# A change to a kernel

A Trainium2 kernel in Tile. Each change is traced through the code before it is run; then its result is given, and at the end why.

## The inputs

From the reference program:

~~~python
kernel_name = 'mk_prb_d1_jaxref_r2_d10c29'
_drawn_inputs = setup_inputs
def setup_inputs(seed: int=0):
    np.random.seed(seed)
    _w = jnp.asarray
    def _L0_attn_setup():
        import jax, jax.numpy as jnp
        import numpy as np
        B, S, D, H = (4, 1024, 512, 16)
        HD = D // H
        key = jax.random.key(seed)
        ks = jax.random.split(key, 5)
        s = 1.0 / np.sqrt(D)
        return {'x': jax.random.normal(ks[0], (B, S, D), dtype=jnp.float32), 'W_attn': jax.random.normal(ks[1], (D, 3 * D), dtype=jnp.float32) * s, 'b_attn': jnp.zeros((3 * D,), dtype=jnp.float32), 'W_proj': jax.random.normal(ks[2], (D, D), dtype=jnp.float32) * s, 'b_proj': jnp.zeros((D,), dtype=jnp.float32)}
    _L0_attn_in = _L0_attn_setup()
    def _L0_ffn_setup():
        import jax, jax.numpy as jnp
        import numpy as np
        BLOCK = 16
        _GRID = jnp.array([0.0, 0.5, 1.0, 1.5, 2.0, 3.0, 4.0, 6.0], dtype=jnp.float32)
        _MID = jnp.array([0.25, 0.75, 1.25, 1.75, 2.5, 3.5, 5.0], dtype=jnp.float32)
        def fp4_quant_dequant(x):
            shape = x.shape
            xb = x.reshape(shape[:-1] + (shape[-1] // BLOCK, BLOCK))
            scale = jnp.max(jnp.abs(xb), axis=-1, keepdims=True) / 6.0
            scale = jnp.maximum(scale, jnp.float32(1e-12))
            xn = xb / scale
            idx = jnp.searchsorted(_MID, jnp.abs(xn))
            q = _GRID[idx] * jnp.sign(xn) * scale
            return q.reshape(shape)
        def fp4_linear(x, w):
            xq = fp4_quant_dequant(x)
            wq = fp4_quant_dequant(w)
            return jnp.einsum('bsk,nk->bsn', xq, wq)
        key = jax.random.key(seed)
        k1, k2, k3, k4 = jax.random.split(key, 4)
        H, I = (512, 1408)
        x = jax.random.normal(k1, (4, 2048, H), dtype=jnp.float32)
        w_gate = jax.random.normal(k2, (I, H), dtype=jnp.float32) * 0.02
        w_up = jax.random.normal(k3, (I, H), dtype=jnp.float32) * 0.02
        w_down = jax.random.normal(k4, (H, I), dtype=jnp.float32) * 0.02
        return {'x': x, 'w_gate': w_gate, 'w_up': w_up, 'w_down': w_down}
    _L0_ffn_in = _L0_ffn_setup()
    _d = {'L0_attn_x': _L0_attn_in['x'], 'L0_attn_W_attn': _L0_attn_in['W_attn'], 'L0_attn_b_attn': _L0_attn_in['b_attn'], 'L0_attn_W_proj': _L0_attn_in['W_proj'], 'L0_attn_b_proj': _L0_attn_in['b_proj'], 'L0_ffn_w_gate': _L0_ffn_in['w_gate'], 'L0_ffn_w_up': _L0_ffn_in['w_up'], 'L0_ffn_w_down': _L0_ffn_in['w_down']}
    _x0 = _d['L0_attn_x']
    _d['L0_attn_x'] = jax.random.normal(jax.random.fold_in(jax.random.key(seed), 1), (8, 1024, 512), dtype=_x0.dtype)
    del _x0
    return _d
def setup_inputs(seed=0):
    import zlib
    import numpy as np
    out = dict(_drawn_inputs(seed))
    spreads = {'L0_attn_b_attn': (0.0, 0.1), 'L0_attn_b_proj': (0.0, 0.1)}
    factors = {}
    for name, (base, spread) in spreads.items():
        noise = np.random.default_rng([zlib.crc32(name.encode()), seed]).standard_normal(out[name].shape)
        drawn = base * np.exp(spread * noise) if base else spread * noise
        out[name] = jnp.asarray(drawn.astype(out[name].dtype))
    for name, factor in factors.items():
        out[name] = (out[name] * factor).astype(out[name].dtype)
    return out
~~~

## The kernel

This version passes the check below. Parts that the changes do not touch are left out, as marked.

~~~python
import itertools
from contextlib import ExitStack
import concourse.bass as bass
import concourse.tile as tile
from concourse import mybir
from concourse.masks import make_causal_mask, make_identity
from concourse._compat import with_exitstack
F32 = mybir.dt.float32
F32R = mybir.dt.float32r
BF16 = mybir.dt.bfloat16
I32 = mybir.dt.int32
AF = mybir.ActivationFunctionType
ALU = mybir.AluOpType
AX = mybir.AxisListType
PSUM = bass.MemoryType.PSUM
DRAM = bass.MemoryType.DRAM
P = 128
HEADS = 16
BLOCK = 16
EPS = 1e-5
MASKED = -1e30
@with_exitstack
# ... lines 23 to 34 left out
):
    nc = tc.nc
    B, S, D = x.shape
    I = w_gate.shape[0]
    HD = D // HEADS
    NC = D // P
    NI = I // P
    NT = S // P
    QT = 2
    QW = QT * P
    HPC = P // HD
    HU = 2
    NU = HEADS // HU
    assert NU == NT
    QG = 4
    W = QG * P
    AHEAD = 2 * NT
    LAG = 2
    LAST = NT + 2
    SOONER = 0.3
    QUEUE = 2.0
    LATE = 0.6
    SURE = 0.4
    SPREAD = 1.4
    HOP = 0.2
    TABLE = 1.3
    AHEAD_OF_OTHERS = 0.6
    SCALE = HD**-0.5
    CW = 4 * P
    chunks = [(c, min(CW, I - c)) for c in range(0, I, CW)]
    const = ctx.enter_context(tc.tile_pool(name="const", bufs=1))
    p1 = ctx.enter_context(tc.tile_pool(name="p1", bufs=1))
    p2 = ctx.enter_context(tc.tile_pool(name="p2", bufs=2))
    p3 = ctx.enter_context(tc.tile_pool(name="p3", bufs=3))
    p4 = ctx.enter_context(tc.tile_pool(name="p4", bufs=4))
    p5 = ctx.enter_context(tc.tile_pool(name="p5", bufs=5))
    p6 = ctx.enter_context(tc.tile_pool(name="p6", bufs=6))
    p8 = ctx.enter_context(tc.tile_pool(name="p8", bufs=8))
    dram = ctx.enter_context(tc.tile_pool(name="dram", bufs=6, space=DRAM))
    ps_g = ctx.enter_context(tc.tile_pool(name="ps_g", bufs=1, space=PSUM))
    ps_a = ctx.enter_context(tc.tile_pool(name="ps_a", bufs=1, space=PSUM))
    ident = const.tile([P, P], F32, name="ident")
    make_identity(nc, ident)
    mask = const.tile([P, P], F32, name="mask")
    make_causal_mask(nc, mask, mask_val=MASKED)
    power = const.tile([P, 1], F32, name="power")
    nc.gpsimd.memset(power, -0.5)
    pick_f = p2.tile([P, HPC, P], F32, name="full")
    pick = const.tile([P, HPC, P], F32R, name="pick")
# ... lines 84 to 87 left out
    zeros = p2.tile([P, W], F32, name="high")
    nc.gpsimd.memset(zeros, 0.0)
    shifts = []
    for k in range(2):
        sh = const.tile([P, W], F32R, name=f"shT{k}")
        nc.vector.tensor_copy(sh, zeros)
        shifts.append(sh)
    bqk = const.tile([P, 2, NC], F32, name="bqk")
    bv = const.tile([P, NC], F32, name="bv")
    bp = const.tile([P, D], F32, name="bp")
    wgT = const.tile([P, NC, I], F32, name="wgT")
    wuT = const.tile([P, NC, I], F32, name="wuT")
    wdT = const.tile([P, NI, D], F32, name="wdT")
    wa_in = w_attn.rearrange("(c p) f -> p c f", p=P)
    wp_in = w_proj.rearrange("(c p) f -> p c f", p=P)
    clock = [0.0]
    free = {"act": 0.0, "dve": 0.0, "pool": 0.0}
    table = [None]
    waiting_list = []
    def on(engine, us, after=0.0):
        free[engine] = max(free[engine], clock[0], after + HOP) + us
        return free[engine]
    def act(columns, after=0.0, function="other"):
        if function == "other":
            function = table[0]
        switch = TABLE if function != table[0] else 0.0
        table[0] = function
        return on("act", 0.17 + 0.00083 * columns + switch, after)
    def dve(us, after=0.0):
        return on("dve", us, after)
    def pool(us, after=0.0):
        return on("pool", us, after)
    class Later:
        def __init__(self, us, action):
            self.due, self.action = clock[0] + us, action
            waiting_list.append(self)
        def now(self):
            if self.action is not None:
                action, self.action = self.action, None
                action()
    def passed(us):
        end = clock[0] + us
        while True:
            due = [e for e in waiting_list if e.due <= end]
            if not due:
                break
            first = min(due, key=lambda e: e.due)
            waiting_list.remove(first)
            clock[0] = max(clock[0], first.due)
            first.now()
        clock[0] = end
    class Banks:
        def __init__(self):
            self.tiles = [ps_g.tile([P, W], F32, name=f"bank{k}") for k in range(6)]
            self.at = [0.0] * 6
            self.held = set()
        def when(self, count):
            return sorted(self.at)[count - 1] if count else 0.0
        def take(self):
            while len(self.held) == len(self.tiles):
                passed(0.2)
            k = min((k for k in range(len(self.tiles)) if k not in self.held), key=self.at.__getitem__)
            self.at[k] = float("inf")
            self.held.add(k)
            return k, self.tiles[k]
        def expect(self, k, time):
            self.at[k] = time
        def back(self, k, time):
            self.at[k] = time
            self.held.remove(k)
    banks = Banks()
    class Ring:
        def __init__(self, pool, name, src, count=None):
            self.pool, self.name, self.src, self.count = pool, name, src, count
            self.cols = itertools.cycle(range(0, src.shape[2], 2 * P))
            self.loaded, self.later = [], []
        def load_in(self, us):
            self.later.append(Later(us, self.load))
        def load(self):
            if self.count is not None:
                self.count -= 1
                if self.count < 0:
                    return
            col = next(self.cols)
            w = self.pool.tile([P, NC, 2 * P], F32, name=self.name)
            nc.sync.dma_start(out=w, in_=self.src[:, :, col : col + 2 * P])
            self.loaded.append(w)
        def take(self):
            while not self.loaded:
                self.later.pop(0).now()
            return self.loaded.pop(0)
    ring_a = Ring(p2, "wa", wa_in, B * NT // QT * 3 * D // (2 * P))
    ring_p = Ring(p1, "wp", wp_in)
    def load_biases():
        nc.sync.dma_start(out=bv, in_=b_attn[2 * D : 3 * D].rearrange("(c p) -> p c", p=P))
        nc.sync.dma_start(out=bp, in_=b_proj.partition_broadcast(P))
        wide = p1.tile([P, NC, P], F32, name="inv_y")
        nc.vector.tensor_copy(wide, bv.unsqueeze(2).broadcast_to([P, NC, P]))
        for half in range(2):
            wp = ring_p.take()
            k, bank = banks.take()
            pb = bank[:, : 2 * P]
            for c in range(NC):
                nc.tensor.matmul(pb, lhsT=wide[:, c, :], rhs=wp[:, c, :], start=(c == 0), stop=(c == NC - 1))
            cols = slice(half * 2 * P, (half + 1) * 2 * P)
            nc.vector.tensor_tensor(bp[:, cols], pb, bp[:, cols], ALU.add)
            ring_p.load()
            passed(1.8)
            banks.back(k, dve(0.4))
    running = []
    class Quantised:
        def __init__(self, src, w, xs, after=0.0):
            while len(running) > 1:
                running[0].done()
            running.append(self)
            self.out, self.end = xs, 0.0
            self.left = []
            start = max(0.0, after - clock[0])
            for wide, us, engine, action in self.operations(src, w, xs):
                us = us + wide * w / CW
                self.left.append(Later(start, lambda us=us, engine=engine, action=action: self.one(us, engine, action)))
                start += SPREAD * us
            self.expected = clock[0] + start
        def one(self, us, engine, action):
            action()
            self.end = on(engine, us, self.end)
        def ready(self):
            return self.expected if any(e.action for e in self.left) else self.end
        def wait(self):
            while self.ready() > clock[0] + 0.05:
                yield 0.0, self.ready(), 1
        def done(self):
            for entry in self.left:
                entry.now()
            if self in running:
                running.remove(self)
            return self.out
        def operations(self, src, w, xs):
            nb = w // BLOCK
            blocks = lambda a: a.rearrange("p (n e) -> p n e", e=BLOCK)
            spread = lambda a: a.unsqueeze(2).broadcast_to([P, nb, BLOCK])
            scale = p4.tile([P, CW // BLOCK], F32, name="scale")[:, :nb]
            inv = p4.tile([P, CW // BLOCK], F32, name="inv")[:, :nb]
            step = p2.tile([P, CW], F32, name="step")[:, :w]
            def scales():
                nc.vector.tensor_scalar(scale, scale, 1.0 / 6.0, 1e-12, ALU.mult, ALU.max)
                nc.vector.reciprocal(inv, scale)
                nc.vector.tensor_scalar_mul(inv, inv, 1.0 - 2.0**-24)
            def powers():
                nc.vector.tensor_scalar(
                    step.bitcast(I32), xs.bitcast(I32), 0x7F800000, None, ALU.bitwise_and
                )
                nc.vector.tensor_scalar(step, step, 1.0, 1.5 * 2.0**22, ALU.max, ALU.mult)
            return [
# ... lines 242 to 252 left out
                (0.7, 0.0, "dve", lambda: nc.vector.tensor_tensor(xs, xs, step, ALU.add)),
                (0.7, 0.0, "dve", lambda: nc.vector.tensor_tensor(xs, xs, step, ALU.subtract)),
                (0.7, 0.0, "dve", lambda: nc.vector.tensor_tensor(blocks(xs), blocks(xs), spread(scale), ALU.mult)),
            ]
    def transposed(dst, src, n):
        k, bank = banks.take()
        for i in range(n):
            nc.tensor.transpose(bank[:, i * P : (i + 1) * P], src[:, i * P : (i + 1) * P], ident)
        nc.scalar.copy(dst, bank[:, : n * P].rearrange("p (n e) -> p n e", e=P))
        end = act(n * P, clock[0] + 0.11 * n)
        banks.back(k, end)
        return end
    def weights_quantised():
        pieces = []
        for src, dst in ((w_gate, wgT), (w_up, wuT), (w_down, wdT)):
            rows, cols = src.shape
            for r in range(0, rows, P):
                for c in range(0, cols, CW):
                    pieces.append((src, dst, r, c, min(CW, cols - c)))
        def load(src, dst, r, c, w):
            raw = p3.tile([P, CW], F32, name="hid")[:, :w]
            nc.sync.dma_start(out=raw, in_=src[r : r + P, c : c + w])
            return raw
        loaded = [load(*piece) for piece in pieces[:3]]
        done = []
        yield 0.0, clock[0] + 4.0, 0
        for k, piece in enumerate(pieces):
            raw = loaded.pop(0)
            done.append((piece, Quantised(raw, piece[4], raw)))
            while len(done) > (1 if k + 1 < len(pieces) else 0):
                (_, dst, r, c, w), wq = done.pop(0)
                yield from wq.wait()
                transposed(dst[:, c // P : (c + w) // P, r : r + P], wq.done(), w // P)
                if len(pieces) > k + 2:
                    loaded.append(load(*pieces[k + 2]))
                yield 0.11 * w / P, 0.0, 0, 0.5
    def load_tokens(tl):
        tl.xt = p2.tile([P, D], F32, name="xt")
        nc.sync.dma_start(out=tl.xt, in_=x[tl.b, tl.t * P : (tl.t + 1) * P, :])
    def normed(tl):
        xt = tl.xt
        stats = p4.tile([P, 6], F32, name="stats")
        mv = p4.tile([P, 2], F32, name="mv")
        rstd = p4.tile([P, 1], F32, name="rstd")
        nc.vector.bn_stats(stats, xt)
        nc.vector.bn_aggr(mv, stats)
        nc.vector.tensor_scalar_add(rstd, mv[:, 1:2], EPS)
        nc.gpsimd.tensor_tensor(rstd, rstd, power, ALU.pow)
        yield 0.0, pool(0.6, dve(1.1)), 0
        nc.vector.tensor_scalar(xt, xt, mv[:, 0:1], rstd, ALU.subtract, ALU.mult)
        tl.ready = dve(0.57)
        tl.xn = dram.tile([P, D], F32, name="xn_kept", bufs=AHEAD + LAG + 4)
        tl.kept = Later(tl.ready - clock[0] + 0.5, lambda: nc.sync.dma_start(out=tl.xn, in_=xt))
    def prepare(tl):
        i = tl.t % QT
        if i == 0:
            tl.batch.xnT = p1.tile([P, NC, QW], F32, name="xnT")
        yield 0.0, tl.ready, 1
        end = transposed(tl.batch.xnT[:, :, i * P : (i + 1) * P], tl.xt, NC)
        yield 0.45, 0.0, 0
        tl.kept.now()
        if tl.n + 2 < N:
            load_tokens(tiles[tl.n + 2])
        if tl.n + 1 < N:
            yield from normed(tiles[tl.n + 1])
        if i == QT - 1:
            yield from project(tl.batch, tl.t // QT, end)
    stored = []
    def settle(entries):
        while entries:
            entries.pop(0).now()
    def quantised(tl):
        tl.kept.now()
        xs = p1.tile([P, CW], F32, name="xs")
        nc.sync.dma_start(out=xs, in_=tl.xn)
        yield 0.0, clock[0] + 5.0, 0
        xq = Quantised(xs, D, xs)
        yield from xq.wait()
        xqT = p3.tile([P, NC, P], F32, name="xqT")
        tl.there = transposed(xqT, xq.done(), NC)
        tl.xqT = xqT
        yield 0.45, 0.0, 0
    def project(batch, g, after):
        xnT = batch.xnT
        yield 0.0, after, 1
        for s in range(2):
            for f in range(0, NC, 2):
                wa = ring_a.take()
                k, bank = banks.take()
                pq = bank.rearrange("p (j t) -> p j t", j=2)
                for j in range(2):
                    for c in range(NC):
                        nc.tensor.matmul(
                            pq[:, j, :],
                            lhsT=wa[:, c, j * P : (j + 1) * P],
                            rhs=xnT[:, c, :],
                            start=(c == 0),
                            stop=(c == NC - 1),
                        )
                ring_a.load_in(3.44 + HOP)
                settle(stored)
                full = p2.tile([P, 2, QW], F32, name="full")
                for j in range(2):
                    nc.scalar.activation(
                        full[:, j, :],
                        pq[:, j, :],
                        AF.Identity,
                        bias=bqk[:, s, f + j : f + j + 1],
                        scale=SCALE if s == 0 else 1.0,
                    )
                    end = act(QW, clock[0] + 1.7 * (j + 1))
                banks.back(k, end)
                high = p2.tile([P, 2, QW], F32R, name="high")
                low = full.bitcast(F32R)
                def split(full=full, high=high, low=low):
                    nc.vector.tensor_copy(high, full)
                    nc.vector.tensor_tensor(low, full, high.bitcast(F32), ALU.subtract)
                    dve(1.15)
                def store(s=s, f=f, high=high, low=low):
                    for piece, part in ((0, high), (1, low)):
                        nc.sync.dma_start(
                            out=batch.qk[s, piece, f : f + 2, :, g * QW : (g + 1) * QW].rearrange("f p t -> p f t"),
                            in_=part.bitcast(F32),
                        )
                stored.append(Later(end - clock[0] - 0.3, split))
                stored.append(Later(end - clock[0] + 2.0, store))
                yield 3.44, 0.0, 1
        for f in range(0, NC, 2):
            wa = ring_a.take()
            k, bank = banks.take()
            pv = bank.rearrange("p (i t) -> p i t", i=QT)
            for i in range(QT):
                for c in range(NC):
                    nc.tensor.matmul(
                        pv[:, i, :],
                        lhsT=xnT[:, c, i * P : (i + 1) * P],
                        rhs=wa[:, c, :],
                        start=(c == 0),
                        stop=(c == NC - 1),
                    )
            ring_a.load_in(3.44 + HOP)
            settle(stored)
            v_out = p2.tile([P, QT, 2 * P], F32, name="full")
            nc.scalar.copy(v_out, pv)
            end = act(W, clock[0] + 3.44)
            banks.back(k, end)
            def store(f=f, v_out=v_out):
                nc.sync.dma_start(
                    out=batch.v[g * QT : (g + 1) * QT, :, f * P : (f + 2) * P].rearrange("t p e -> p t e"), in_=v_out
                )
            stored.append(Later(end - clock[0] + 0.5, store))
            yield 3.44, 0.0, 1
    def load_half(un, h):
        f, r0 = un.u * HU // HPC, un.u * HU % HPC
        for name, pool, s, pieces, lst in (("qs", p5, 0, (0, 0, 1, 1), un.qs), ("ks", p6, 1, (0, 1, 0, 1), un.ks)):
            tl = pool.tile([P, HU, W], F32R, name=name)
            for g, piece in enumerate(pieces):
                nc.sync.dma_start(
                    out=tl.bitcast(F32)[g * HD : (g + 1) * HD],
                    in_=un.batch.qk[s, piece, f, r0 * HD : (r0 + HU) * HD, h * W : (h + 1) * W].rearrange(
                        "(r d) t -> d r t", d=HD
                    ),
                )
            lst.append(tl)
    def load_values(un):
        for h in range(2):
            v = p4.tile([P, QG, HU * HD], F32, name="vs")
            cols = slice(un.u * HU * HD, (un.u + 1) * HU * HD)
            nc.sync.dma_start(
                out=v, in_=un.batch.v[h * QG : (h + 1) * QG, :, cols].rearrange("t p e -> p t e")
            )
            un.vs.append(v)
    def maxima(un):
        NK = QG * HU
        neg = p2.tile([P, 3, NK], F32, name="neg")
        sums = p2.tile([P, 3, NK], F32, name="row_sums")
        older = []
        def summed(bank, sc, n, kind, k, count):
            for j in range(count):
                part = sc[:, j * n : (j + 1) * n]
                nc.scalar.activation(
                    part,
                    part,
                    AF.Exp,
                    bias=neg[:, kind, k + j : k + j + 1],
# ... lines 438 to 482 left out
        least = p2.tile([P, NK], F32, name="least")
        nc.vector.tensor_tensor(least, neg[:, 1, :], neg[:, 2, :], ALU.min)
        gap = p2.tile([P, 2, NK], F32, name="gap")
        for part in range(2):
# ... lines 487 to 492 left out
        high = p2.tile([P, 2, NK], F32R, name="neg_high")
        stat = p2.tile([P, 3, 2, HU, QG], F32, name="stat")
# ... lines 495 to 504 left out
        statT = p2.tile([rows, P], F32, name="statT")
        nc.scalar.copy(statT, pt[:rows, :P])
        end = act(P, clock[0] + 0.15)
        banks.back(bank, end)
        def store():
            un.shift = dram.tile([2, 2, HU, W], F32, name="shift_kept")
            nc.sync.dma_start(
                out=un.shift.rearrange("e q r (i p) -> (e q r i) p", p=P), in_=statT[: 2 * 2 * NK, :]
            )
            nc.sync.dma_start(
                out=un.batch.inverses[un.u].rearrange("q r (i p) -> (q r i) p", p=P), in_=statT[2 * 2 * NK :, :]
            )
            Later(3.0, load)
        def load():
            un.shT = shifts[un.n % 2]
            for q in range(2):
                for r in range(HU):
                    row = (q * HU + r) * HD
                    nc.sync.dma_start(out=un.shT.bitcast(F32)[row : row + 2, :], in_=un.shift[:, q, r, :])
            un.ready = clock[0] + 4.0
        Later(end - clock[0] + 0.5, store)
        yield 0.15, 0.0, 0
    def weigh(un):
# ... lines 528 to 532 left out
        def loads(Q):
            if un.n + 2 < N:
                load_half(units[un.n + 2], Q)
            if un.n + 1 < N and Q == 0:
                load_values(units[un.n + 1])
        yield 0.0, un.ready, 2
        for Q in range(2):
            Later(1.0, lambda Q=Q: loads(Q))
            y = ps_a.tile([P, W], F32, name="y")
            last = (Q + 1) * QG - 1
            waiting = []
            def weighted():
                for j, r, pr, q0 in waiting:
                    h, jj = j // QG, j % QG
                    row = (j % 2 * HU + r) * HD
# ... lines 548 to 555 left out
                    )
                return 0.3 + (W - min(q0 for _, _, _, q0 in waiting)) * 0.0017
            ready = 0.0
            for j in range(last + 1):
# ... lines 560 to 562 left out
                for r in range(HU):
# ... lines 564 to 574 left out
                    pr = p8.tile([P, W], F32, name="pr")
# ... lines 576 to 593 left out
                    fresh.append((j, r, pr, 0 if j < 2 else q0))
                if j % 2 == 0 and waiting:
                    yield 2 * cost, max(ready, emptied), 0
                    yield weighted(), 0.0, 2
# ... lines 598 to 604 left out
            yu = p1.tile([P, W], F32, name="yu")
            nc.scalar.copy(yu, y)
            emptied = act(W, clock[0] + cost)
            def store(Q=Q, yu=yu):
                rows = slice(r0 * HD, (r0 + HU) * HD)
                for part in range(2):
                    nc.sync.dma_start(
                        out=un.batch.y[part, f, rows, Q * W : (Q + 1) * W],
                        in_=yu[part * HU * HD : (part + 1) * HU * HD, :],
                    )
                un.batch.units_done += Q
            Later(emptied - clock[0] + 0.5, store)
            yield cost, 0.0, 2
    def network(tiles):
        emptied = [0.0]
        def turn(job):
            yield from job.hq.wait()
            job.hqT = p2.tile([P, CW // P, P], F32, name="hqT")
            job.turned = transposed(job.hqT[:, : job.w // P, :], job.hq.done(), job.w // P)
            yield 0.11 * job.w / P, 0.0, 0
        def down(job):
            tl = job.tl
            yield 0.0, max(job.turned, emptied[0] if job.i0 == 0 else 0.0), 0
            if job.i0 == 0:
                tl.acc = ps_a.tile([P, D], F32, name="acc")
                tl.xr = p3.tile([P, D], F32, name="res")
                nc.sync.dma_start(out=tl.xr, in_=x[tl.b, tl.t * P : (tl.t + 1) * P, :])
                def with_bias():
                    nc.gpsimd.tensor_tensor(tl.xr, tl.xr, bp, ALU.add)
                    pool(1.35)
                tl.biased = Later(6.0, with_bias)
            for j in range(job.w // P):
# ... lines 637 to 640 left out
                if i == NI - 1:
# ... lines 642 to 645 left out
                    tl.part = dram.tile([P, D], F32, name="part_kept", bufs=NT + 10)
# ... lines 647 to 651 left out
        def product(job, wT):
# ... lines 653 to 657 left out
            for c in range(NC):
                nc.tensor.matmul(
# ... lines 660 to 662 left out
                    start=(c == 0),
                    stop=(c == NC - 1),
                )
                if c == 1:
                    yield 1.72 * job.w / CW, 0.0, 0
        def gated(job):
            job.hid = p3.tile([P, CW], F32, name="hid")[:, : job.w]
            nc.scalar.activation(job.hid, job.g, AF.Silu)
            job.gated = act(job.w, clock[0] + 1.72 * job.w / CW, "silu")
            banks.back(job.bank, job.gated)
        def hidden(job):
            nc.vector.tensor_tensor(job.hid, job.hid, job.g, ALU.mult)
            end = dve(0.7, max(job.gated, clock[0] + 1.72 * job.w / CW))
            banks.back(job.bank, end)
            job.hq = Quantised(job.hid, job.w, job.hid, end)
        def jobs():
            for tl in tiles:
                for i0, w in chunks:
                    yield Job(tl, i0, w)
        stream = jobs()
        older = []
        while True:
            pair = [job for job in (next(stream, None), next(stream, None)) if job is not None]
            if not pair and not older:
                return
            for job in pair:
                yield from product(job, wgT)
                if job is pair[-1]:
                    for each in pair:
                        gated(each)
                yield 1.72 * job.w / CW, 0.0, 0
            if older:
                yield from down(older[0])
            for k, job in enumerate(pair):
                yield from product(job, wuT)
                hidden(job)
                yield 1.72 * job.w / CW, 0.0, 0
                if k == 0 and older[1:]:
                    yield from turn(older[1])
            if older[1:]:
                if not pair:
                    yield from turn(older[1])
                yield from down(older[1])
            if pair:
                yield from turn(pair[0])
            older = pair
    resident = []
    def finish(tl):
        t = tl.t
        while tl.batch.units_done < NU or tl.stored is None:
            yield 0.0, clock[0] + 1.0, 0
        def load_part():
            tl.stored.now()
            part = p3.tile([P, D], F32, name="res")
            nc.sync.dma_start(out=part, in_=tl.part)
            return part
        cols = slice(t * P, (t + 1) * P)
        parts = []
        for part in range(2):
            yT = p1.tile([P, NC, P], F32, name=f"yT{part}")
            nc.sync.dma_start(out=yT, in_=tl.batch.y[part, :, :, cols].rearrange("f p t -> p f t"))
            parts.append(yT)
        yT, more = parts
        inv = p1.tile([P, NC, P], F32, name="inv_y")
        heads = tl.batch.inverses.rearrange("(f u) q r t -> q u r f t", u=HPC // HU)
        for r in range(HPC):
            nc.sync.dma_start(
                out=inv[r * HD : (r + 1) * HD],
                in_=heads[t // QG, r // HU, r % HU, :, t % QG * P : (t % QG + 1) * P].partition_broadcast(HD),
            )
        part = load_part()
        yield 0.0, clock[0] + 6.0, 0, 1.0
        nc.vector.tensor_tensor(yT, yT, more, ALU.add)
        nc.vector.tensor_tensor(yT, yT, inv, ALU.mult)
        yield 0.0, dve(1.5), 1, 1.0
        for half in range(2):
            k, bank = banks.take()
            po = bank[:, : 2 * P]
            cols = slice(half * 2 * P, (half + 1) * 2 * P)
            wp = resident[half] if resident else ring_p.take()
            for c in range(NC):
                nc.tensor.matmul(po, lhsT=yT[:, c, :], rhs=wp[:, c, :], start=(c == 0), stop=(c == NC - 1))
            if not resident:
                ring_p.load_in(1.72 + HOP)
            def add(part=part, cols=cols, po=po, k=k):
                nc.vector.tensor_tensor(part[:, cols], po, part[:, cols], ALU.add)
                banks.back(k, dve(0.42))
            added = Later(1.72 + HOP, add)
            yield 1.72, 0.0 if resident else clock[0] + 6.0, 1 - half
        def store():
            added.now()
            nc.sync.dma_start(out=out[tl.b, t * P : (t + 1) * P, :], in_=part)
        Later(2.0, store)
    class Batch:
        def __init__(self):
            self.qk = dram.tile([2, 2, NC, P, S], F32, name="qk_kept")
            self.v = dram.tile([NT, P, D], F32, name="v_kept")
            self.y = dram.tile([2, NC, P, S], F32, name="y_kept")
            self.inverses = dram.tile([NU, 2, HU, W], F32, name="inv_kept")
            self.units_done = 0
    class Job:
        def __init__(self, tl, i0, w):
            self.tl, self.i0, self.w = tl, i0, w
    class Tile:
        def __init__(self, n):
            self.n, self.b, self.t = n, n // NT, n % NT
            self.part, self.stored, self.xqT, self.ready = None, None, None, 0.0
    class Unit:
        def __init__(self, n):
            self.n, self.b, self.u = n, n // NU, n % NU
            self.qs, self.ks, self.vs, self.shT, self.ready = [], [], [], None, 0.0
        @property
        def batch(self):
            return batches[self.b]
    class Stream:
        def __init__(self, parts):
            self.parts, self.steps = iter(parts), iter(())
            self.at, self.ready, self.banks = 0.0, 0.0, 0
        def step(self):
            while True:
                said = next(self.steps, None)
                if said is not None:
                    break
                part = next(self.parts, None)
                if part is None:
                    return False
                self.steps, self.total, self.begin, self.length = part
                self.done = 0.0
                if self.begin > self.at:
                    self.at = self.begin
                    return True
            cost, self.ready, self.banks = said[:3]
            self.done += said[-1] if len(said) > 3 else cost
            self.at = self.begin + self.length * min(self.done / self.total, 1.0)
            passed(cost)
            return True
    def merge(live):
        start = lambda s: max(s.ready, banks.when(s.banks))
        while live:
            least = min(s.at for s in live)
            near = [s for s in live if s.at - least < AHEAD_OF_OTHERS]
            now = [s for s in near if start(s) <= clock[0] - SURE]
            now = now or [s for s in near if start(s) <= clock[0] + 0.05]
            if now:
                s = min(now, key=lambda s: s.at)
            else:
                s = min(near, key=start)
                if start(s) == float("inf"):
                    s = min(live, key=start)
                if start(s) > clock[0]:
                    passed(start(s) - clock[0])
            if not s.step():
                live.remove(s)
    def run(steps):
        merge([Stream([(steps, 1.0, 0.0, 1.0)])])
    def up_to(steps, total, over=[0.0]):
        total += over[0]
        spent = 0.0
        if steps in said_last:
            yield (0.0,) + said_last[steps]
        while spent < total:
            said = next(steps, None)
            if said is None:
                said_last.pop(steps, None)
                return
            said_last[steps] = said[1:3]
            spent += said[-1] if len(said) > 3 else said[0]
            yield said
        over[0] = total - spent
    said_last = {}
    N = B * NT
    PIECES = sum((w.shape[0] // P) * -(-w.shape[1] // CW) for w in (w_gate, w_up, w_down))
    EARLY = PIECES - 6
    tiles = [Tile(n) for n in range(N)]
    units = [Unit(n) for n in range(N)]
    batches = []
    units_begun = [-1]
    def begin(n):
        tl = tiles[n]
        if tl.t == 0:
            batches.append(Batch())
        tl.batch = batches[tl.b]
        return prepare(tl)
    with tc.manual_schedule(
        engines={
            mybir.EngineType.PE,
            mybir.EngineType.Activation,
            mybir.EngineType.DVE,
            mybir.EngineType.Pool,
            mybir.EngineType.SP,
        }
    ):
        load_tokens(tiles[0])
        load_tokens(tiles[1])
        nc.sync.dma_start(out=bqk, in_=b_attn[0 : 2 * D].rearrange("(s c p) -> p s c", p=P, c=NC))
        nc.vector.tensor_scalar_mul(bqk[:, 0, :], bqk[:, 0, :], SCALE)
        ring_a.load()
        ring_a.load()
        run(normed(tiles[0]))
        weights_steps = weights_quantised()
        part, late = EARLY * 0.25, [0.0]
        def prepared(first, last):
            return itertools.chain(*(begin(n) for n in range(first, last)))
        merge(
            [
                Stream([(prepared(0, NT), 10.8 * NT, 0.0, 1.0)]),
                Stream([(up_to(weights_steps, part, late), part, 0.0, 1.0)]),
            ]
        )
        settle(stored)
        ring_p.load()
        for n, h in ((0, 0), (0, 1), (1, 0), (1, 1)):
            load_half(units[n], h)
        load_values(units[0])
        net = network(tiles)
        TILE = sum(4 * 1.72 * w / CW + w / P * 0.97 for _, w in chunks)
        def first_maxima():
            yield 0.0, clock[0] + 6.0, 1
            yield from maxima(units[0])
        merge(
            [
                Stream([(prepared(NT, AHEAD), 10.8 * NT, 0.0, 1.0)]),
                Stream([(up_to(weights_steps, part, late), part, 0.0, 1.0)]),
                Stream([(first_maxima(), 6.0, 0.3, 0.7)]),
            ]
        )
        load_biases()
        def last_weights():
            for half in range(2):
                wp = p2.tile([P, NC, 2 * P], F32, name="wa")
                nc.sync.dma_start(out=wp, in_=wp_in[:, :, half * 2 * P : (half + 1) * 2 * P])
                resident.append(wp)
            yield 0.0, 0.0, 0
        def networks():
            yield weights_steps, (PIECES - EARLY) * 0.5, 0.0, LAG
            for n in range(N):
                yield up_to(net, TILE), TILE, n + LAG, 1.0
        def preparations():
            for n in range(AHEAD, N, QT):
                yield prepared(n, n + QT), 10.8 * QT, n - AHEAD, QT
            yield last_weights(), 1.0, N - AHEAD + 1, 0.0
        merge(
            [
                Stream((weigh(un), 17.5, un.n, 1.0) for un in units),
                Stream((maxima(un), 6.0, un.n - 1 - SOONER, 1.0) for un in units[1:]),
                Stream(networks()),
                Stream((quantised(tl), 0.45, tl.n + LAG - 1, 0.5) for tl in tiles),
                Stream(preparations()),
                Stream((finish(tl), 4.5, tl.n + LAST, 1.0) for tl in tiles),
            ]
        )
        passed(100.0)
_INS = [
    "L0_attn_x",
# ... lines 917 to 924 left out
_OUTS = [((8, 1024, 512), "float32")]
def kernel(**inputs):
    import numpy as _np
    import concourse.bacc as _bacc
    import concourse.tile as _tile
    from concourse import mybir as _mybir
    from concourse.bass_utils import run_bass_kernel_spmd as _run
    nc = _bacc.Bacc("TRN2", target_bir_lowering=False, num_devices=1)
    arrays, args = {}, []
    for name in _INS:
        a = _np.ascontiguousarray(inputs[name])
        arrays[f"in_{name}_dram"] = a
        args.append(nc.dram_tensor(f"in_{name}_dram", a.shape, _mybir.dt.from_np(a.dtype), kind="ExternalInput").ap())
    for i, (shape, dtype) in enumerate(_OUTS):
        dt = _mybir.dt.from_np(_np.dtype(dtype))
        args.append(nc.dram_tensor(f"out_{i}_dram", shape, dt, kind="ExternalOutput").ap())
# ... lines 941 to 946 left out
~~~

## The check

Each version is built for the chip and then run in the instruction-level simulator with its race detector on. The run must end, and the outputs must be finite and agree with the reference within bounds. A version can fail by a data race, a semaphore race, a deadlock, NaN or inf, wrong values, a read of memory that it has not written, or a refusal by the build. The simulator fills memory that was never written with NaN and refuses most reads of bytes that still belong to an earlier tile. Tile gives a tile its slot at its first write; tiles of one tag take their slots in the order in which the code first writes them, while other ready work may be reordered; a deadlock over slots is found when the kernel is built.

## Change 1, to the kernel above

~~~diff
--- before.py
+++ after.py
@@ -176,7 +176,7 @@
             while not self.loaded:
                 self.later.pop(0).now()
             return self.loaded.pop(0)
-    ring_a = Ring(p2, "wa", wa_in, B * NT // QT * 3 * D // (2 * P))
+    ring_a = Ring(p2, "wa", wa_in, (B * NT - AHEAD) // QT * 3 * D // (2 * P))
     ring_p = Ring(p1, "wp", wp_in)
     def load_biases():
         nc.sync.dma_start(out=bv, in_=b_attn[2 * D : 3 * D].rearrange("(c p) -> p c", p=P))
@@ -298,25 +298,31 @@
         nc.vector.bn_aggr(mv, stats)
         nc.vector.tensor_scalar_add(rstd, mv[:, 1:2], EPS)
         nc.gpsimd.tensor_tensor(rstd, rstd, power, ALU.pow)
-        yield 0.0, pool(0.6, dve(1.1)), 0
-        nc.vector.tensor_scalar(xt, xt, mv[:, 0:1], rstd, ALU.subtract, ALU.mult)
-        tl.ready = dve(0.57)
-        tl.xn = dram.tile([P, D], F32, name="xn_kept", bufs=AHEAD + LAG + 4)
-        tl.kept = Later(tl.ready - clock[0] + 0.5, lambda: nc.sync.dma_start(out=tl.xn, in_=xt))
-    def prepare(tl):
-        i = tl.t % QT
-        if i == 0:
-            tl.batch.xnT = p1.tile([P, NC, QW], F32, name="xnT")
-        yield 0.0, tl.ready, 1
-        end = transposed(tl.batch.xnT[:, :, i * P : (i + 1) * P], tl.xt, NC)
-        yield 0.45, 0.0, 0
-        tl.kept.now()
-        if tl.n + 2 < N:
-            load_tokens(tiles[tl.n + 2])
-        if tl.n + 1 < N:
-            yield from normed(tiles[tl.n + 1])
-        if i == QT - 1:
-            yield from project(tl.batch, tl.t // QT, end)
+        end = pool(0.6, dve(1.1))
+        def apply():
+            nc.vector.tensor_scalar(xt, xt, mv[:, 0:1], rstd, ALU.subtract, ALU.mult)
+            tl.ready = dve(0.57)
+            tl.xn = dram.tile([P, D], F32, name="xn_kept", bufs=AHEAD + LAG + 4)
+            tl.kept = Later(tl.ready - clock[0] + 0.5, lambda: nc.sync.dma_start(out=tl.xn, in_=xt))
+        tl.applied = Later(end - clock[0] + HOP, apply)
+    def prepare(n):
+        pair = tiles[n : n + QT]
+        if pair[0].t == 0:
+            batches.append(Batch())
+        batch = batches[pair[0].b]
+        xnT = p1.tile([P, NC, QW], F32, name="xnT")
+        for i, tl in enumerate(pair):
+            while tl.applied is None:
+                yield 0.0, clock[0] + 0.5, 0
+            tl.applied.now()
+            yield 0.0, tl.ready, 1
+            end = transposed(xnT[:, :, i * P : (i + 1) * P], tl.xt, NC)
+            yield 0.45, 0.0, 0
+            tl.kept.now()
+        for i, tl in enumerate(tiles[n + QT : n + 2 * QT]):
+            Later(0.5 + i, lambda tl=tl: load_tokens(tl))
+            Later(6.0 + 2 * i, lambda tl=tl: normed(tl))
+        yield from project(batch, xnT, pair[0].t // QT, end, n < AHEAD)
     stored = []
     def settle(entries):
         while entries:
@@ -332,24 +338,29 @@
         tl.there = transposed(xqT, xq.done(), NC)
         tl.xqT = xqT
         yield 0.45, 0.0, 0
-    def project(batch, g, after):
-        xnT = batch.xnT
+    resident_a = []
+    def project(batch, xnT, g, after, first):
         yield 0.0, after, 1
         for s in range(2):
             for f in range(0, NC, 2):
-                wa = ring_a.take()
+                if first:
+                    halves = [w[:, :, :] for w in resident_a[s * NC + f : s * NC + f + 2]]
+                else:
+                    wa = ring_a.take()
+                    halves = [wa[:, :, j * P : (j + 1) * P] for j in range(2)]
                 k, bank = banks.take()
                 pq = bank.rearrange("p (j t) -> p j t", j=2)
                 for j in range(2):
                     for c in range(NC):
                         nc.tensor.matmul(
                             pq[:, j, :],
-                            lhsT=wa[:, c, j * P : (j + 1) * P],
+                            lhsT=halves[j][:, c, :],
                             rhs=xnT[:, c, :],
                             start=(c == 0),
                             stop=(c == NC - 1),
                         )
-                ring_a.load_in(3.44 + HOP)
+                if not first:
+                    ring_a.load_in(3.44 + HOP)
                 settle(stored)
                 full = p2.tile([P, 2, QW], F32, name="full")
                 for j in range(2):
@@ -378,7 +389,7 @@
                 stored.append(Later(end - clock[0] + 2.0, store))
                 yield 3.44, 0.0, 1
         for f in range(0, NC, 2):
-            wa = ring_a.take()
+            wa = resident_a[2 * NC + f // 2] if first else ring_a.take()
             k, bank = banks.take()
             pv = bank.rearrange("p (i t) -> p i t", i=QT)
             for i in range(QT):
@@ -390,7 +401,8 @@
                         start=(c == 0),
                         stop=(c == NC - 1),
                     )
-            ring_a.load_in(3.44 + HOP)
+            if not first:
+                ring_a.load_in(3.44 + HOP)
             settle(stored)
             v_out = p2.tile([P, QT, 2 * P], F32, name="full")
             nc.scalar.copy(v_out, pv)
@@ -707,31 +719,42 @@
                 yield from turn(pair[0])
             older = pair
     resident = []
-    def finish(tl):
+    def fetch(tl):
         t = tl.t
-        while tl.batch.units_done < NU or tl.stored is None:
-            yield 0.0, clock[0] + 1.0, 0
-        def load_part():
-            tl.stored.now()
+        cols = slice(t * P, (t + 1) * P)
+        if tl.b == B - 1:
+            both = p6.tile([P, 2, NC, P], F32, name="ks")
+            parts = [both[:, part] for part in range(2)]
+            more = p5.tile([P, 2, NC, P], F32, name="qs")
+            inv, part = more[:, 0], more[:, 1].rearrange("p c t -> p (c t)")
+        else:
+            parts = [p1.tile([P, NC, P], F32, name=f"yT{part}") for part in range(2)]
+            inv = p1.tile([P, NC, P], F32, name="inv_y")
             part = p3.tile([P, D], F32, name="res")
-            nc.sync.dma_start(out=part, in_=tl.part)
-            return part
-        cols = slice(t * P, (t + 1) * P)
-        parts = []
-        for part in range(2):
-            yT = p1.tile([P, NC, P], F32, name=f"yT{part}")
-            nc.sync.dma_start(out=yT, in_=tl.batch.y[part, :, :, cols].rearrange("f p t -> p f t"))
-            parts.append(yT)
-        yT, more = parts
-        inv = p1.tile([P, NC, P], F32, name="inv_y")
+        for k, yT in enumerate(parts):
+            nc.sync.dma_start(out=yT, in_=tl.batch.y[k, :, :, cols].rearrange("f p t -> p f t"))
         heads = tl.batch.inverses.rearrange("(f u) q r t -> q u r f t", u=HPC // HU)
         for r in range(HPC):
             nc.sync.dma_start(
                 out=inv[r * HD : (r + 1) * HD],
                 in_=heads[t // QG, r // HU, r % HU, :, t % QG * P : (t % QG + 1) * P].partition_broadcast(HD),
             )
-        part = load_part()
-        yield 0.0, clock[0] + 6.0, 0, 1.0
+        tl.stored.now()
+        nc.sync.dma_start(out=part, in_=tl.part)
+        tl.inputs = parts[0], parts[1], inv, part
+        tl.fetched = clock[0] + 6.0
+    def finish(tl):
+        t = tl.t
+        while tl.batch.units_done < NU or tl.stored is None:
+            yield 0.0, clock[0] + 1.0, 0
+        if tl.fetched is None:
+            fetch(tl)
+        yield 0.0, tl.fetched, 0, 1.0
+        if tl.b == B - 1:
+            for later in tiles[tl.n + 1 : tl.n + 3]:
+                if later.stored is not None and later.fetched is None:
+                    fetch(later)
+        yT, more, inv, part = tl.inputs
         nc.vector.tensor_tensor(yT, yT, more, ALU.add)
         nc.vector.tensor_tensor(yT, yT, inv, ALU.mult)
         yield 0.0, dve(1.5), 1, 1.0
@@ -766,7 +789,10 @@
     class Tile:
         def __init__(self, n):
             self.n, self.b, self.t = n, n // NT, n % NT
-            self.part, self.stored, self.xqT, self.ready = None, None, None, 0.0
+            self.part, self.stored, self.xqT, self.applied, self.fetched = None, None, None, None, None
+        @property
+        def batch(self):
+            return batches[self.b]
     class Unit:
         def __init__(self, n):
             self.n, self.b, self.u = n, n // NU, n % NU
@@ -837,12 +863,6 @@
     units = [Unit(n) for n in range(N)]
     batches = []
     units_begun = [-1]
-    def begin(n):
-        tl = tiles[n]
-        if tl.t == 0:
-            batches.append(Batch())
-        tl.batch = batches[tl.b]
-        return prepare(tl)
     with tc.manual_schedule(
         engines={
             mybir.EngineType.PE,
@@ -852,17 +872,25 @@
             mybir.EngineType.SP,
         }
     ):
-        load_tokens(tiles[0])
-        load_tokens(tiles[1])
+        for tl in tiles[:QT]:
+            load_tokens(tl)
+        for k in range(2 * NC):
+            w = p8.tile([P, NC, P], F32, name="pr")
+            nc.sync.dma_start(out=w, in_=wa_in[:, :, k * P : (k + 1) * P])
+            resident_a.append(w)
         nc.sync.dma_start(out=bqk, in_=b_attn[0 : 2 * D].rearrange("(s c p) -> p s c", p=P, c=NC))
         nc.vector.tensor_scalar_mul(bqk[:, 0, :], bqk[:, 0, :], SCALE)
-        ring_a.load()
-        ring_a.load()
-        run(normed(tiles[0]))
+        passed(3.0)
+        for tl in tiles[:QT]:
+            normed(tl)
         weights_steps = weights_quantised()
+        for col in range(2 * D, 3 * D, 2 * P):
+            w = p2.tile([P, NC, 2 * P], F32, name="wa")
+            nc.sync.dma_start(out=w, in_=wa_in[:, :, col : col + 2 * P])
+            resident_a.append(w)
         part, late = EARLY * 0.25, [0.0]
         def prepared(first, last):
-            return itertools.chain(*(begin(n) for n in range(first, last)))
+            return itertools.chain(*(prepare(n) for n in range(first, last, QT)))
         merge(
             [
                 Stream([(prepared(0, NT), 10.8 * NT, 0.0, 1.0)]),
@@ -886,6 +914,8 @@
                 Stream([(first_maxima(), 6.0, 0.3, 0.7)]),
             ]
         )
+        ring_a.load()
+        ring_a.load()
         load_biases()
         def last_weights():
             for half in range(2):
~~~

### Trace

1. Hunks in order.
 - `ring_a` count: from `B * NT // QT * 6` to `(B * NT - AHEAD) // QT * 6`. Tag `wa`, p2.
 - `normed` becomes a plain function. The scaling moves into `apply`, a `Later` held in `tl.applied`. Tags `xt`, `mv`, `rstd`, `xn_kept`.
 - `prepare(n)` now handles a pair, with `xnT` as a local p1 tile. The next pair's loads and norms are `Later` entries.
 - `project` gets `xnT` and `first`; when `first`, weights come from `resident_a`.
 - `finish` is split into `fetch` and `finish`. The last batch takes its inputs in slots of `ks` (p6) and `qs` (p5), with prefetch of two tiles.
 - `Tile` loses `ready` and gains `applied`, `fetched` and a `batch` property; `begin` is gone.
 - The prologue loads eight `pr` tiles (p8) and two `wa` tiles; `ring_a.load()` twice moves after the second merge.

2. Ring count. B = 8, NT = 8, N = 64, AHEAD = 16. New count: 48 // 2 * 3 * 512 // 256 = 24 * 6 = 144. `prepared(16, 64)` makes 24 calls of `prepare`, each taking 4 + 2 = 6 tiles, so 144 takes. Two initial loads plus one `load_in` per take give 146 attempts; the last two return at `if self.count < 0: return`. Columns cycle 0, 256, ..., 1280, six per projection, starting at 0 for the first ring projection. Aligned.

3. Resident weights by index. Tiles 0..7 hold `wa_in[:, :, k * P : (k + 1) * P]`. For s, f, j the old column was s*512 + f*128 + j*128; `resident_a[s * NC + f + j]` starts at (4s + f + j)*128, the same. At s = 1, f = 2: entries 6 and 7, columns 768 and 896. V: `resident_a[2 * NC + f // 2]` is entry 8 or 9, columns 1024 and 1280. `halves[j][:, c, :]` is [128, 128] F32 against F32 `xnT`, as before. The V loads come before the first merge, hence before any projection.

4. Do the resident tiles block slots? `pr` has eight slots of 2 KiB and all eight are filled. `[P, NC, P]` and `[P, W]` are both 2 KiB. The visible writer of `pr` is `weigh`, run only in the third merge, after the last `first` projection (n = 14) has been emitted in the second merge. `maxima(units[0])` runs in the second merge and some of its lines are left out; its printed lines do exponentials in place on a bank and no `pr`. For `wa`, `ring_a.load()` now follows the second merge, so both resident readers are emitted before it. The DMA on SP then waits only on earlier matmuls. The last `wa` users, `last_weights`, follow the final `prepare`, when all 144 tiles have been taken. No cycle here.

5. Is `normed` ever called without work being done? It has no `yield` now, and its callers are the direct call in the prologue and the lambda; none iterates over it. `run` is left unused. For tiles 0 and 1 the loads are emitted first, then `passed(3.0)`, then statistics, so nothing reads `xt` unwritten.

6. Pair trips. prepare(0): `applied` of tiles 0 and 1 exists; `now()` emits the scaling and sets `tl.ready` and `tl.kept` before `yield 0.0, tl.ready, 1`. So the removed initialiser of `ready` is not missed. Both transposes and both `kept.now()` are emitted, and then tiles 2 and 3 get loads due at +0.5 and +1.5, norms at +6 and +8. `passed` picks the smallest due first, so each load precedes its norm. Each `xt` slot (two) has had its transpose and its keeping DMA emitted before the new load, so the load waits only on earlier work. Projection costs 6 * 3.44 µs, so the norms fire inside it; otherwise `while tl.applied is None` yields with ready at `clock[0] + 0.5`, and `merge` advances the clock. prepare(62): the slice `tiles[64:66]` is empty.

7. Small tags in the norm. `stats`, `mv`, `rstd` have four slots; at most two tiles are between statistics and `apply`. For the pair after, statistics begin only after the present pair was applied. `rstd` is written by Pool and read by DVE; Tile orders these, since the semaphores are Tile's.

8. `xnT` is one p1 slot. In the chain, prepare(n + 2) starts after prepare(n) has ended, hence after its V matmuls were emitted. The first write in `transposed` waits for PE only.

9. `xn_kept` is a tag of the DRAM pool, with `bufs` 22. Tile n + 3 can now be written while the preparation stream is near position n - 16. Tile n - 19 is read by `quantised` at begin (n - 19) + 1 = n - 18. The `near` window is 0.6, so a stream at n - 16 implies `quantised` beyond n - 16.6, past that read. In emission order that read is about 1.4 ahead, apart from the rare `inf` branch.

10. Batches. `prepare` appends lazily when its first step runs; previously `begin` ran at `prepared(...)`. The first user of batch 0 outside is `load_half(units[0], ...)` after the first merge. For batch b, `load_half(units[n + 2])` comes at position 8b - 2, while prepare(8b) began at 8b - 16 and the batch's last pair ends by 8b - 8. `batches[self.b]` exists and its q, k, v stores are emitted by then. `tl.batch` is a property without setter; the printed code no longer assigns it.

11. `fetch` outside the last batch. It runs only in `finish` after the wait on `units_done` and `stored`. `res` is created before `tl.stored.now()`, but gets its slot at its DMA after it; so the order of first writes is unchanged. `yT0`, `yT1`, `inv_y`: the previous tile's matmuls and product are emitted before the next `finish` starts.

12. `fetch` in the last batch. `both` is [128, 2, 4, 128] F32 = 4 KiB, equal to [128, 2, 512]. `more` likewise, so no tag grows. Are old `qs`/`ks` tiles still wanted? `units_done` reaches 8 only when each unit of batch 7 had its Q = 1 store emitted, after its matmuls; there are no more units to load. So every old reader is earlier in program order.

13. Prefetch trips. finish(56): fetch 56, then 57 and 58. finish(57): already fetched; 58 is there, 59 is fetched. finish(63): the slice is empty. At finish(m), m + 2 is fetched; its `qs` slot is that of m - 3, whose output store is due 2 µs after its end, while tiles m - 2 and m - 1 each cost 3.44 µs. So five slots suffice, and `ks` with six more easily. `later.stored is not None` guards `tl.stored.now()`, so `tl.part` is written before it is read; `y` and `inverses` belong to the same finished batch. The action behind `stored` sits in left-out lines of `down`, called under the same condition as before.

14. Operands. `both[:, part]` and `more[:, 0]` are [128, 4, 128]; `more[:, 1].rearrange("p c t -> p (c t)")` is contiguous [128, 512], so `part[:, cols]` works. DVE takes `po` from PSUM and `part` from SBUF, only one PSUM input, which agrees with the PSUM page of the Trainium skill. `yT`, `more` and `inv` all start at partition 0, so the VectorE page's hang between quadrants does not arise. The four partition broadcasts fill `inv` rows 0..127 (4 * 32). A broadcast source is permitted to repeat by the DMA page.

15. Weighing. The riskiest access is the last batch's inputs in `ks`/`qs` slots, closed by `while tl.batch.units_done < NU`; second is the resident use of all eight `pr` slots, closed by `weigh` starting only in the third merge. What remains open is unseen `maxima` code and schedule drift over tight tags. The forecast is a pass.

Verdict before the run: it passes the check (chance of passing: 84 in 100).

### Result

The version passed the check. It also gave the right result on a Trainium2 chip.

## Why change 1 passed

A near version deadlocked:

~~~text
DeadlockException: Deadlock detected!
Tile res_32803 (needed by I-32804, InstDMACopy from kernel.py::742) is waiting for a slot of tag 'res' (without tag= or offset=, a tile's tag is its name) of pool 'p3' (bufs=3); all of that tag's slots are held by res_32732, res_32764, res_32793.
If the tiles on a line above must be live at the same time, raise bufs= for their tag or give some of them another tag.
  line 970, in kernel: with _tile.TileContext(nc) as tc:
~~~

From that version to this one:

~~~diff
--- before.py
+++ after.py
@@ -726,10 +726,12 @@
             both = p6.tile([P, 2, NC, P], F32, name="ks")
             parts = [both[:, part] for part in range(2)]
-            inv = p5.tile([P, NC, P], F32, name="qs")
+            more = p5.tile([P, 2, NC, P], F32, name="qs")
+            inv, part = more[:, 0], more[:, 1].rearrange("p c t -> p (c t)")
         else:
             parts = [p1.tile([P, NC, P], F32, name=f"yT{part}") for part in range(2)]
             inv = p1.tile([P, NC, P], F32, name="inv_y")
-        for part, yT in enumerate(parts):
-            nc.sync.dma_start(out=yT, in_=tl.batch.y[part, :, :, cols].rearrange("f p t -> p f t"))
+            part = p3.tile([P, D], F32, name="res")
+        for k, yT in enumerate(parts):
+            nc.sync.dma_start(out=yT, in_=tl.batch.y[k, :, :, cols].rearrange("f p t -> p f t"))
         heads = tl.batch.inverses.rearrange("(f u) q r t -> q u r f t", u=HPC // HU)
         for r in range(HPC):
@@ -739,5 +741,4 @@
             )
         tl.stored.now()
-        part = p3.tile([P, D], F32, name="res")
         nc.sync.dma_start(out=part, in_=tl.part)
         tl.inputs = parts[0], parts[1], inv, part
~~~

The place that could most easily have broken is the prefetch in the last batch: each `finish` fetches its own tile if that is not done yet, and up to two later ones, so three fetched tiles can be live.

In the near version each `fetch` took `part` from tag `res` with `bufs=3`, and `down` takes `tl.xr` from the same tag. The message names a fourth: `res_32803`, needed by an `InstDMACopy`, while `res_32732`, `res_32764` and `res_32793` hold all slots. From 32793 to 32803 is 10, which fits one `fetch` directly behind another: the earlier load, two tiles, six loads, then the tile `part`. The two are thus likely the two trips of `for later in tiles[tl.n + 1 : tl.n + 3]`. The other holders are likely the current tile's `part` and either an `xr` or an unstored earlier `part`; the message does not say which. A holder whose last use is emitted behind the waiting load on the same ordered engine cannot free its slot. The message does not state that rule. It says only that the three tiles hold all the slots, and advises a larger `bufs=` or another tag if the tiles must be live at the same time.

The passing version puts `part` in the second half of `more`, in tag `qs`: `inv, part = more[:, 0], more[:, 1].rearrange("p c t -> p (c t)")`. It has five slots, and the attention units have finished with them by `while tl.batch.units_done < NU`. In `fetch`, `res` remains only in the `else` branch, where nothing is prefetched; `down` still takes `tl.xr` from it.

The trace in hindsight. The forecast was right. Steps 12 and 13 decided it: old `qs` and `ks` readers are emitted before `units_done` reaches 8, and five `qs` slots cover the prefetch, since tile m + 2 reuses the slot of m - 3. Missing is a count of `res`: step 11 treats it only outside the last batch, and no step says that keeping `part` there would have run out of three slots. Step 4 rested on left-out lines of `maxima`, step 13 on those of `down`. The passing run settles for this schedule step 4's doubt about the resident `pr` tiles; the chip run also gave the right result.

To carry over. When a load is moved ahead into a prefetch, count for every tag it takes the tiles live at once, including other users of that tag, and compare with `bufs` at the point where the last holder's release is emitted.
